# A change to a kernel

A Trainium2 kernel in raw Bass. Each change is traced through the code before it is run; then its result is given, and at the end why.

## The inputs

From the reference program:

~~~python
kernel_name = 'mk_gps_d2_gnn_r32_f13a30'
~~~

The reference program's inputs, by name, type and shape:

~~~text
x: float32 [3125, 256]
src: int32 [50000]
dst: int32 [50000]
edge_weight: float32 [50000]
L0_gnn_weight: float32 [256, 256]
L0_mix_W_qk: float32 [2, 256, 256]
L0_mix_b_qk: float32 [2, 256]
L0_mix_W_v: float32 [256, 256]
L0_mix_b_v: float32 [256]
L0_mix_gamma: float32 [256]
L0_mix_beta: float32 [256]
L0_ffn_router_w: float32 [32, 256]
L0_ffn_router_b: float32 [32]
L0_ffn_W1: float32 [32, 256, 64]
L0_ffn_b1: float32 [32, 64]
L0_ffn_W2: float32 [32, 64, 256]
L0_ffn_b2: float32 [32, 256]
L1_gnn_W_in: float32 [256, 256]
L1_gnn_b_in: float32 [256]
L1_gnn_W_agg: float32 [3, 256, 256]
L1_gnn_W_self: float32 [3, 256, 256]
L1_gnn_b_hid: float32 [3, 256]
L1_gnn_W_out: float32 [256, 256]
L1_gnn_b_out: float32 [256]
L1_mix_W_qkv: float32 [256, 768]
L1_mix_b_qkv: float32 [768]
L1_mix_W_out: float32 [256, 256]
L1_mix_b_out: float32 [256]
L1_ffn_Wr: float32 [256, 8]
L1_ffn_br: float32 [8]
L1_ffn_W1: float32 [8, 256, 512]
L1_ffn_b1: float32 [8, 512]
L1_ffn_W2: float32 [8, 512, 256]
L1_ffn_b2: float32 [8, 256]
L1_ffn_gamma: float32 [256]
L1_ffn_beta: float32 [256]
~~~

## The kernel

This version passes the check below. Parts that the changes do not touch are left out, as marked.

~~~python
from contextlib import ExitStack
import concourse.bass as bass
from concourse import mybir
F32 = mybir.dt.float32
BF16 = mybir.dt.bfloat16
I32 = mybir.dt.int32
U32 = mybir.dt.uint32
ALU = mybir.AluOpType
ACT = mybir.ActivationFunctionType
AX = mybir.AxisListType.X
P = 128
N, D, E = 3125, 256, 50000
KD = D // P
T = -(-N // P)
TAIL = N - (T - 1) * P
NP = T * P
EC = -(-E // P)
EREST = E - (EC - 1) * P
U = 32
NT = -(-((E + T * (P - 1)) // P) // U) * U
RING = 16
MRING = 8
SLOTS = 4
AHEAD = 4
AW = D + 1
EX, H0 = 32, 64
FT = -(-((N + EX * (P - 1)) // P) // 8) * 8
EX1, H1 = 8, 512
J1 = 2 * H1 // P
EPS = 1e-5
CAPACITY = float(-(-N * 5 // (4 * EX1)))
CH = [(c * 512, min(512, N - c * 512)) for c in range(-(-N // 512))]
CHP = [(c * 512, min(512, NP - c * 512)) for c in range(-(-NP // 512))]
TG = [(0, 8), (8, 8), (16, 6), (22, 3)]
def gps_kernel(nc, x, src, dst, edge_weight, gnn0_W, mix0_Wqk, mix0_bqk, mix0_Wv, mix0_bv, mix0_gamma,
# ... lines 36 to 38 left out
    records_d = nc.dram_tensor("records_d", [P, NT, 3], F32).ap()
    rows_d = nc.dram_tensor("rows_d", [NP, D], F32).ap()
    xs_d = nc.dram_tensor("xs_d", [FT * P, D], F32).ap()
    ys_d = nc.dram_tensor("ys_d", [FT * P, D], F32).ap()
    with ExitStack() as ctx:
        def sb(name, shape, dt=F32):
            return ctx.enter_context(nc.sbuf_tensor(name, shape, dt))
        sems = {}
        def sem(name):
            if name not in sems:
                sems[name] = ctx.enter_context(nc.semaphore(name))
            return sems[name]
        x_sb = sb("x_sb", [P, T, D])
        rows = sb("rows", [P, T, D])
        xT = sb("xT", [P, KD, NP])
        hT = sb("hT", [P, KD, NP])
        vals = sb("vals", [P, T, D])
# ... lines 56 to 73 left out
        ones = sb("ones", [P, P])
# ... lines 75 to 78 left out
        stats = sb("stats", [P, T, 6])
# ... lines 80 to 82 left out
        banks = [ctx.enter_context(nc.psum_tensor(f"bank{i}", [P, 512], F32)) for i in range(8)]
        def cols(a, n):
            return small[:, a:a + n]
# ... lines 86 to 88 left out
        kmax, ksum, kinv = cols(240, 2), cols(242, 2), cols(244, 2)
# ... lines 90 to 96 left out
        EP = EC + 1
# ... lines 98 to 101 left out
        EQ = EP // 4
# ... lines 103 to 140 left out
        WT = oh[:, :, :].rearrange("p a b -> p (a b)").rearrange("p (w k n) -> p w k n", w=2, k=KD)
# ... lines 142 to 153 left out
        def pt(ap):
            return ap.rearrange("(t p) d -> p t d", p=P)
        def kp(ap):
            return ap.rearrange("(k p) n -> p k n", p=P)
        def row(ap):
            return ap.rearrange("(a n) -> a n", a=1)
        def tw(t):
            return P if t < T - 1 else TAIL
        @block.sync
        def _(sp):
# ... lines 164 to 169 left out
            sp.wait_ge(sem("x_pad_set"), 1)
            sp.dma_start(x_sb[:, 0:T - 1, :], pt(x[0:(T - 1) * P, :])).then_inc(sem("x_loaded"), 16)
            sp.dma_start(x_sb[0:TAIL, T - 1, :], x[(T - 1) * P:N, :]).then_inc(sem("x_loaded"), 16)
            w = sem("w_block0")
            sp.dma_start(W0V[:, :, 0:D], kp(gnn0_W)).then_inc(w, 16)
            sp.dma_start(W0V[:, :, D:2 * D], kp(mix0_Wv)).then_inc(w, 16)
            sp.dma_start(Wk, kp(mix0_Wqk[1])).then_inc(w, 16)
            sp.dma_start(Wq, kp(mix0_Wqk[0])).then_inc(w, 16)
            sp.dma_start(colb[:, 0:2], mix0_bqk[1].rearrange("(k p) -> p k", p=P), allow_slow_non_contiguous=True).then_inc(w, 16)
            sp.dma_start(colb[:, 2:4], mix0_bqk[0].rearrange("(k p) -> p k", p=P), allow_slow_non_contiguous=True).then_inc(w, 16)
            sp.dma_start(colb[:, 4:6], mix0_gamma.rearrange("(k p) -> p k", p=P), allow_slow_non_contiguous=True).then_inc(w, 16)
            sp.dma_start(colb[:, 6:8], mix0_beta.rearrange("(k p) -> p k", p=P), allow_slow_non_contiguous=True).then_inc(w, 16)
            sp.dma_start(bcast[:, :], row(mix0_bv).to_broadcast([P, D])).then_inc(w, 16)
            sp.dma_start(rw, ffn0_rw).then_inc(w, 16)
            sp.dma_start(rowb[0:1, 0:EX], row(ffn0_rb)).then_inc(w, 16)
            for a, n in TG:
                sp.wait_ge(sem("rows_ready"), a + n)
                sp.dma_start(pt(rows_d)[:, a:a + n, :], rows[:, a:a + n, :]).then_inc(sem("rows_stored"), 16)
            sp.wait_ge(sem("sort_part0"), 16 * (8 * (EC // U) + EC % U))
            for q in (1, 2, 3):
                sp.wait_ge(sem(f"sort_part{q}"), 16 + 16 * 8 * (EC // U))
            sp.dma_start(recs[:, 0:NT, :], records_d).then_inc(sem("recs_loaded"), 16)
            sp.wait_ge(sem("acc_zero"), 1)
            xs_flat = xs_d.rearrange("(p a) d -> p (a d)", p=P)
# ... lines 194 to 200 left out
            def load_tile(n, s):
                e = sp.value_load(eidx[32:33, bass.ds(n, 1)], min_val=0, max_val=EX - 1)
                f = sem(f"f_loaded{s % 4}")
                sp.dma_start(f_w1[:, s % 4], ffn0_W1[bass.ds(e, 1)].rearrange("a (k p) n -> p (a k) n", p=P)).then_inc(f, 16)
                sp.dma_start(f_w2[:, s, :], ffn0_W2[bass.ds(e, 1)].rearrange("a p n -> (a p) n")).then_inc(f, 16)
# ... lines 206 to 221 left out
            for l in range(3):
# ... lines 223 to 228 left out
                for a, n in TG:
                    sp.wait_ge(sem("rows_ready"), (l + 1) * T + a + n)
                    sp.dma_start(pt(rows_d)[:, a:a + n, :], rows[:, a:a + n, :]).then_inc(sem("rows_stored"), 16)
            sp.wait_ge(sem("lin_taken"), 7 * T)
            sp.dma_start(top[:, 64:80].rearrange("p (k e) -> p k e", e=EX1), kp(ffn1_Wr)).then_inc(sem("wr_loaded"), 16)
            sp.dma_start(rowb[0:1, 512:520], row(ffn1_br)).then_inc(sem("wr_loaded"), 16)
# ... lines 235 to 238 left out
            for k in range(2):
# ... lines 240 to 243 left out
                sp.dma_start(colb[:, k * J1 // 2:(k + 1) * J1 // 2],
                             ffn1_b1[bass.ds(e, 1)].rearrange("a (j p) -> p (a j)", p=P),
                             allow_slow_non_contiguous=True).then_inc(w, 16)
                sp.dma_start(rowb[0:1, k * D:(k + 1) * D], ffn1_b2[bass.ds(e, 1)]).then_inc(w, 16)
            for c in range(9):
                sp.wait_ge(sem("out_ready"), c + 1)
                a, n = 3 * c, 3 if c < 8 else 0
                if n:
                    sp.dma_start(pt(out[a * P:(a + n) * P, :]), vals[:, a:a + n, :]).then_inc(sem("out_stored"), 16)
                else:
                    sp.dma_start(out[a * P:N, :], vals[0:TAIL, a, :]).then_inc(sem("out_stored"), 16)
            sp.wait_ge(sem("out_stored"), 16 * 9)
            sp.wait_ge(sem("rows_stored"), 16 * 4 * len(TG))
        @block.gpsimd
        def _(pool):
            c = sem("consts")
            nc.gpsimd.iota(iota[:, :], pattern=[[1, P]], base=0, channel_multiplier=0,
                           allow_small_or_imprecise_dtypes=True).then_inc(c, 1)
            pool.wait_ge(c, 1)
            nc.gpsimd.iota(iotaT, pattern=[[1, NT]], base=0, channel_multiplier=0,
                           allow_small_or_imprecise_dtypes=True).then_inc(c, 1)
            pool.wait_ge(c, 2)
            nc.gpsimd.iota(rowid[:, :], pattern=[[0, 1]], base=0, channel_multiplier=1,
                           allow_small_or_imprecise_dtypes=True).then_inc(c, 1)
            nc.gpsimd.memset(ones[:, :], 1.0).then_inc(c, 1)
            nc.gpsimd.memset(ident[:, :], 0.0).then_inc(c, 1)
            pool.wait_ge(c, 5)
            nc.gpsimd.affine_select(out=ident[:, :], in_=ident[:, :], compare_op=ALU.not_equal, fill=1.0, base=0,
                                    pattern=[[-1, P]], channel_multiplier=1).then_inc(c, 1)
            nc.gpsimd.affine_select(out=tri[:, :], in_=ones[:, :], compare_op=ALU.is_gt, fill=0.0, base=0,
                                    pattern=[[1, P]], channel_multiplier=-1).then_inc(c, 1)
            nc.gpsimd.tensor_scalar(rowok[:, :], rowid[:, :], float(TAIL), None, ALU.is_lt).then_inc(c, 1)
            copied = sem("sort_copied")
            def fill(h, j):
                nc.gpsimd.tensor_copy(idx[:, 8 * h:8 * h + 8], addr[:, bass.ds(j, 8)]).then_inc(copied, 1)
                nc.gpsimd.tensor_copy(srt[:, 8 * h:8 * h + 8, :], edge[:, bass.ds(j, 8), :]).then_inc(copied, 1)
            def scatter(u, rows_n, part):
                pool.indirect_dma_start(records_d.rearrange("p t c -> (p t) c"),
                                        bass.IndirectOffsetOnAxis(ap=idx[0:rows_n, u:u + 1], axis=0),
                                        srt[0:rows_n, u, :], None).then_inc(sem(f"sort_part{part}"), 16)
# ... lines 284 to 291 left out
            with pool.Fori(0, EC // U) as it:
                for q in range(4):
                    if q == 3:
                        pool.wait_ge(sem("edge_slots"), it + 2)
                    pool.wait_ge(sem(f"sort_part{(q + 1) % 4}"), it * 128 + (128 if q == 3 else 16))
                    fill((q + 1) % 4, it * U + 8 * q + 8)
                    pool.wait_ge(copied, it * 8 + (2 * q + 2))
# ... lines 299 to 304 left out
            def gathers(a):
                pool.wait_ge(sem("rows_stored"), 16 * len(TG) * (a + 1))
                with pool.Fori(0, NT // U) as it:
                    for q in range(U // 8):
                        pool.wait_ge(sem("gather_idx"), it * (U // 8) + (a * NT // 8 + q + 1))
                        for u in range(8 * q, 8 * q + 8):
                            if u % 4 == 0:
                                pool.wait_ge(sem("product"), it * U + (a * NT + u + 4 + U - RING))
                                pool.sem_inc(sem("turn"))
                            pool.indirect_dma_start(g[:, u % RING, 0:D], None, rows_d,
                                                    bass.IndirectOffsetOnAxis(ap=idx[:, u:u + 1], axis=0))\
                                .then_inc(sem(f"gathered{u % RING}"), 16)
                pool.wait_ge(sem("product"), U + (a + 1) * NT)
                pool.sem_inc(sem("agg_gathered"))
            gathers(0)
            pool.wait_ge(sem("zeros_stored"), 64)
            pool.wait_ge(sem("pos_ready"), 1)
            for t in range(T):
                pool.indirect_dma_start(xs_d, bass.IndirectOffsetOnAxis(ap=posI[0:tw(t), t:t + 1], axis=0),
                                        rows[0:tw(t), t, :], None).then_inc(sem("tokens_scattered"), 16)
            with pool.Fori(0, FT // 4) as it:
                for s in range(4):
                    pool.wait_ge(sem("f_y_ready"), it * 4 + (s + 3))
                    pool.sem_inc(sem("turn"))
                    pool.dma_start(ys_d[bass.ds((it * 4 + s) * P, P), :], f_y[:, s, :]).then_inc(sem(f"f_stored{s}"), 16)
            for s in range(4):
                pool.wait_ge(sem(f"f_stored{s}"), 16 * FT // 4)
            for t in range(T):
                pool.indirect_dma_start(vals[0:tw(t), t, :], None, ys_d,
                                        bass.IndirectOffsetOnAxis(ap=posI[0:tw(t), t:t + 1], axis=0))\
                    .then_inc(sem("tokens_back"), 16)
            for a in range(1, 4):
                gathers(a)
        @block.scalar
        def _(act):
            step = [0]
            def link(ins):
                step[0] += 1
                ins.then_inc(sem("act_step"), 1)
                act.wait_ge(sem("act_step"), step[0])
            def sqrt_of(k):
                act.wait_ge(sem("var_ready"), k + 1)
                nc.scalar.sqrt(ln[:, 1, :], ln[:, 0, :]).then_inc(sem("sqrt_ready"), 1)
            def take_transposed(s, dest, relu=False, rows_stage=None):
                for t in range(T + 2):
                    if t < T:
                        act.wait_ge(sem("tr_done"), s * T + t + 1)
                        nc.scalar.activation(dest[:, :, t * P:(t + 1) * P],
                                             banks[t % 2][:, 0:2 * P].rearrange("p (k n) -> p k n", k=KD),
                                             ACT.Relu if relu else ACT.Copy).then_inc(sem("tr_taken"), 1)
                    if rows_stage is not None and t >= 2:
                        act.wait_ge(sem("lin_done"), rows_stage * T + t - 1)
                        nc.scalar.copy(rows[:, t - 2, :], banks[4 + t % 2][:, 0:D]).then_inc(sem("lin_taken"), 1)
                        act.wait_ge(sem("lin_taken"), rows_stage * T + t - 1)
                        act.sem_inc(sem("rows_ready"), 1)
            def take_linearT(first, chunks, dest, bias):
                for e in range(KD):
                    for c, (a, n) in enumerate(chunks):
                        i = e * len(chunks) + c
                        act.wait_ge(sem("lt_done"), first + i + 1)
                        nc.scalar.activation(dest[:, e, a:a + n], banks[2 + i % 2][:, 0:n], ACT.Identity,
                                             bias=bias[:, e:e + 1]).then_inc(sem("lt_taken"), 1)
            def indices(a, it, parts):
                for q in parts:
                    act.wait_ge(sem("product"), it * U + (a * NT + 8 * q + 8))
                    nc.scalar.copy(idx[:, 8 * (q % 4):8 * (q % 4) + 8], recs[:, bass.ds(it * U + 8 * q, 8), 0])\
                        .then_inc(sem("gather_idx"), 1)
            def link_loop(ins, name, k, n, i):
                ins.then_inc(sem(name), 1)
                act.wait_ge(sem(name), k * n + (i + 1))
            def mix_first(k):
                act.wait_ge(sem("m_kv_done"), k + 1)
                nc.scalar.copy(s_x, xT[:, :, bass.ds(k * P, P)]).then_inc(sem("m_x"), 1)
                act.wait_ge(sem("m_proj"), k + 1)
                link_loop(nc.scalar.activation(s_junk, banks[2][:, 0:D], ACT.Copy, accum_out=m1[:, 0:1]), "m_link", k, 3, 0)
                link_loop(nc.scalar.mul(m1[:, 1:2], m1[:, 0:1], -1.0 / D), "m_link", k, 3, 1)
                nc.scalar.activation(s_k2, banks[2][:, 0:D], ACT.Square, bias=m1[:, 1:2],
                                     accum_out=m1[:, 2:3]).then_inc(sem("m_square"), 1)
                nc.scalar.copy(s_v, banks[2][:, D:2 * D])
                act.wait_ge(sem("m_scale"), k + 1)
                link_loop(nc.scalar.mul(s_k2, s_k2, m1[:, 4:5]), "m_link", k, 3, 2)
                nc.scalar.square(s_k4, s_k2).then_inc(sem("m_k4"), 1)
            def mix_second(k):
                act.wait_ge(sem("n_mixed"), k + 1)
                act.wait_ge(sem("n_scale"), k + 1)
                nc.scalar.copy(s_x, xT[:, :, bass.ds(k * P, P)]).then_inc(sem("n_x"), 1)
                act.wait_ge(sem("n_proj"), k + 1)
                link_loop(nc.scalar.activation(s_junk, banks[2][:, 0:D], ACT.Copy, accum_out=m1[:, 0:1]), "n_alink", k, 3, 0)
# ... lines 393 to 400 left out
            def self_rows(l, k):
                act.wait_ge(sem("self_taken"), k + (l * T + 1))
                nc.scalar.copy(s_h, hT[:, :, bass.ds(k * P, P)]).then_inc(sem("self_x"), 1)
            def beside(l, k):
                if l > 0:
                    self_rows(l, k)
                if l == 0:
                    mix_first(k)
                elif l == 1:
                    mix_second(k)
            def layer(l):
                last = NT // U - 1
                indices(l + 1, 0, (0, 1))
                with act.Fori(0, last) as it:
                    indices(l + 1, it, (2, 3))
                    beside(l, it * 2)
                    indices(l + 1, it, (4, 5))
                    beside(l, it * 2 + 1)
                indices(l + 1, last, (2, 3))
                beside(l, last * 2)
# ... lines 421 to 424 left out
            for k in range(KD):
                nc.scalar.activation(hT[:, k, 0:N], hT[:, k, 0:N], ACT.Exp, bias=kmax[:, k:k + 1],
                                     accum_out=ksum[:, k:k + 1]).then_inc(sem("exp_ready"), 1)
            for t in range(T):
                act.wait_ge(sem("et_done"), t + 1)
# ... lines 430 to 448 left out
            take_transposed(1, xT)
            act.wait_ge(sem("lin_taken"), 3 * T)
            w = sem("w_gnn1")
            act.dma_start(Wio[:, 0], kp(gnn1_Win)).then_inc(w, 16)
            act.dma_start(Wio[:, 1], kp(gnn1_Wout)).then_inc(w, 16)
            for l in range(3):
                act.dma_start(Was[:, l, :, 0:D], kp(gnn1_Wagg[l])).then_inc(w, 16)
                act.dma_start(Was[:, l, :, D:2 * D], kp(gnn1_Wself[l])).then_inc(w, 16)
            act.dma_start(colb[:, 8:10], gnn1_bin.rearrange("(k p) -> p k", p=P), allow_slow_non_contiguous=True).then_inc(w, 16)
            act.dma_start(colb[:, 10:12], mix1_bqkv[2 * D:3 * D].rearrange("(k p) -> p k", p=P), allow_slow_non_contiguous=True).then_inc(w, 16)
            def take_xT(n, b):
                act.wait_ge(sem("f_xt_done"), n + 1)
                act.wait_ge(sem("f_h_done"), n + 1)
                nc.scalar.copy(f_xT[:, b], banks[b][:, 0:2 * P].rearrange("p (k n) -> p k n", k=KD))\
                    .then_inc(sem("f_xt_taken"), 1)
            def take_h(n, b):
                act.wait_ge(sem("f_h_done"), n + 3)
                act.wait_ge(sem("f_o_done"), n + 1)
                nc.scalar.activation(f_h[:, b, :], banks[2 + b][0:H0, 0:P], ACT.Relu).then_inc(sem("f_h_taken"), 1)
            def load_x(n, s):
                act.dma_start(f_x[:, s, :], xs_d[bass.ds(n * P, P), :]).then_inc(sem(f"f_x_loaded{s}"), 16)
# ... lines 470 to 511 left out
            sqrt_of(3)
            take_transposed(6, xT)
            act.wait_ge(sem("rt_exp"), 1)
            nc.scalar.activation(top[0:1, 16:24], top[0:1, 8:16], ACT.Exp).then_inc(sem("rt_exp_done"), 1)
            act.wait_ge(sem("rt_exp"), 2)
            nc.scalar.activation(top[0:1, 16:24], top[0:1, 8:16], ACT.Exp).then_inc(sem("rt_exp_done"), 1)
            act.wait_ge(sem("rt_exp"), 3)
            nc.scalar.activation(top[0:1, 50:52], top[0:1, 48:50], ACT.Exp).then_inc(sem("rt_exp_done"), 1)
            act.wait_ge(sem("w_ffn1"), 160)
            i = 0
            for c in range(9):
                n = 384 if c < 8 else P
                for j in range(J1):
                    act.wait_ge(sem("h1_done"), i + 1)
                    if j == 0 and c >= 2:
                        act.wait_ge(sem("y1_done"), 3 * (c - 1))
                    nc.scalar.activation(gel[:, c % 2, j, 0:n], banks[i % 4][:, 0:n], ACT.Gelu,
                                         bias=colb[:, j:j + 1]).then_inc(sem("h1_taken"), 1)
                    i += 1
        @block.vector
        def _(dve):
            step = [0]
            V = nc.vector
            def link(ins):
                step[0] += 1
                ins.then_inc(sem("dve_step"), 1)
                dve.wait_ge(sem("dve_step"), step[0])
            def layer_norm(k, source, dest, ready, after=None):
                for t in range(T):
                    last = V.bn_stats(stats[:, t, :], source[:, t, :])
                link(last)
                for t in range(T):
                    last = V.bn_aggr(mv[:, t, :], stats[:, t, :])
                link(last)
                V.tensor_scalar(ln[:, 0, :], mv[:, :, 1], EPS, None, ALU.add).then_inc(sem("var_ready"), 1)
                dve.wait_ge(sem("sqrt_ready"), k + 1)
                link(V.reciprocal(ln[:, 2, :], ln[:, 1, :]))
                newton(ln[:, 2, :], ln[:, 0, :], ln[:, 3, :])
                for t in range(T + 4):
                    if t < T:
                        V.tensor_scalar(dest[:, t, :], source[:, t, :], mv[:, t, 0:1], ln[:, 2, t:t + 1],
                                        ALU.subtract, ALU.mult).then_inc(sem(ready), 1)
                    if after and t >= 4:
                        after(t - 4)
            def newton(r, v, tmp):
                link(V.tensor_tensor(tmp, r, r, ALU.mult))
                link(V.tensor_tensor(tmp, tmp, v, ALU.mult))
                link(V.tensor_scalar(tmp, tmp, -0.5, 1.5, ALU.mult, ALU.add))
                link(V.tensor_tensor(r, r, tmp, ALU.mult))
            V.memset(zero_row, 0.0).then_inc(sem("zero_row"), 1)
            V.memset(srcI[:, EC - 1:EC], T * P).then_inc(sem("edge_pad_set"), 1)
            V.memset(dstI[:, EC - 1:EC], 0).then_inc(sem("edge_pad_set"), 1)
            V.memset(wE[:, EC - 1:EC], 0.0).then_inc(sem("edge_pad_set"), 1)
            V.memset(x_sb[:, T - 1, :], 0.0).then_inc(sem("x_pad_set"), 1)
            link(V.memset(recs[:, :, :], 0.0))
            V.memset(recs[:, :, 1], -1.0).then_inc(sem("recs_empty"), 1)
# ... lines 568 to 582 left out
            def slots_of(nb, pre, total, k):
                dve.wait_ge(sem("bin_counts"), k + 1)
                link(V.tensor_scalar(cntI[:, 0:nb], total, float(P - 1), None, ALU.add))
                link(V.tensor_scalar(cntI[:, 0:nb], cntI[:, 0:nb], 7, None, ALU.logical_shift_right))
                link(V.tensor_copy(cnt[:, 0:nb], cntI[:, 0:nb]))
                link(V.tensor_tensor_scan(endt[:, 0:nb], ones[:, 0:nb], cnt[:, 0:nb], 0.0, ALU.mult, ALU.add))
                link(V.tensor_tensor(off[:, 0:nb], endt[:, 0:nb], cnt[:, 0:nb], ALU.subtract))
                link(V.tensor_scalar(off[:, 0:nb], off[:, 0:nb], float(P), -1.0, ALU.mult, ALU.add))
                link(V.tensor_tensor(off[:, 0:nb], off[:, 0:nb], pre, ALU.add))
# ... lines 592 to 617 left out
            for t in range(T):
                b = banks[4 + t % 2]
                dve.wait_ge(sem("lin_done"), t + 1)
                V.tensor_copy(rows[:, t, :], b[:, 0:D]).then_inc(sem("rows_ready"), 1)
                V.tensor_tensor(vals[:, t, :], b[:, D:2 * D], bcast[:, :], ALU.add).then_inc(sem("lin_taken"), 1)
            dve.wait_ge(sem("lin_taken"), T)
            dve.sem_inc(sem("v_bias_used"))
            dve.wait_ge(sem("lt_taken"), KD * len(CH))
            for k in range(KD):
                last = V.tensor_reduce(kmax[:, k:k + 1], hT[:, k, 0:N], AX, ALU.max, negate=True)
# ... lines 628 to 647 left out
            for t in range(T):
                dve.wait_ge(sem("lin_done"), T + t + 1)
                V.tensor_tensor(x_sb[:, t, :], x_sb[:, t, :], banks[4 + t % 2][:, 0:D], ALU.add)\
                    .then_inc(sem("lin_taken"), 1)
            def row_matrices(a, slot, tiles, done):
                m = oh[:, slot:slot + AHEAD, :]
                ins = V.tensor_tensor(m, iota[:, :].unsqueeze(1).to_broadcast([P, AHEAD, P]),
                                      recs[:, tiles, 1].unsqueeze(2).to_broadcast([P, AHEAD, P]), ALU.is_equal)
                if a == 0:
                    ins.then_inc(sem("matrix_01"), 1)
                    dve.wait_ge(sem("matrix_01"), done)
                    ins = V.tensor_tensor(m, m, recs[:, tiles, 2].unsqueeze(2).to_broadcast([P, AHEAD, P]), ALU.mult)
                ins.then_inc(sem("row_matrix"), 1)
            def sum_products(a, it, u):
                if u % AHEAD == 0:
                    row_matrices(a, (u + AHEAD) % MRING, bass.ds(it * U + (u + AHEAD), AHEAD),
                                 it * (U // AHEAD) + (u // AHEAD + 2))
                tile = dve.value_load(bins[:, bass.ds(it * U + u, 1)]).with_bounds(min_val=0, max_val=T)
                if u % 2 == 0:
                    dve.wait_ge(sem("product"), it * U + (a * NT + u + 2 + U))
                dve.wait_ge(sem("summed"), it * U + (a * NT + u + SLOTS))
                to = acc[:, bass.ds(tile, 1), :].rearrange("p a b -> p (a b)")
                V.tensor_tensor(to, to, banks[4 + u % SLOTS][:, 0:AW], ALU.add).then_inc(sem("summed"), 1)
            def start_sums(a):
                dve.wait_ge(sem("rows_stored"), 16 * len(TG) * (a + 1))
                V.memset(g[:, :, D:AW], 1.0).then_inc(sem("g_ones"), 1)
                row_matrices(a, 0, slice(0, AHEAD), 1)
            def take_self(k):
                dve.wait_ge(sem("self_done"), k[1])
                V.tensor_tensor(vals[:, bass.ds(k[0], 1), :].rearrange("p a b -> p (a b)"), banks[3][:, D:2 * D],
                                bcast[:, :], ALU.add).then_inc(sem("self_taken"), 1)
# ... lines 679 to 703 left out
            def link_loop(ins, name, k, n, i):
                ins.then_inc(sem(name), 1)
                dve.wait_ge(sem(name), k * n + (i + 1))
            def layer_sums(l):
                start_sums(l + 1)
                last = NT // U - 1
                with dve.Fori(0, last) as it:
                    for u in range(U):
                        beside(l, it * 2 + u // 16, u % 16)
                        sum_products(l + 1, it, u)
                for u in range(U):
                    if u < 16:
                        beside(l, last * 2, u)
                    sum_products(l + 1, last, u)
                dve.wait_ge(sem("summed"), (l + 2) * NT + SLOTS)
            dve.wait_ge(sem("recs_loaded"), 16)
            dve.wait_ge(sem("zeros_stored"), 64)
            start_sums(0)
            with dve.Fori(0, NT // U) as it:
                for u in range(U):
                    sum_products(0, it, u)
            dve.wait_ge(sem("summed"), NT + SLOTS)
            link(V.tensor_tensor(x_sb[:, :, :], x_sb[:, :, :], acc[:, 0:T, 0:D], ALU.add))
            dve.wait_ge(sem("rows_stored"), 16 * len(TG))
            def take_logits(t):
                dve.wait_ge(sem("lin_done"), 2 * T + t + 1)
                V.tensor_copy(r_lg[:, t, :], banks[4 + t % 2][:, 0:EX]).then_inc(sem("lin_taken"), 1)
            layer_norm(1, x_sb, rows, "normed", after=take_logits)
            dve.wait_ge(sem("lin_taken"), 3 * T)
            for t in range(T):
                last = V.max(out=r_m8[:, t, :], in_=r_lg[:, t, :])
# ... lines 735 to 741 left out
            link(V.tensor_scalar(r_oh[:, :, T - 1], r_oh[:, :, T - 1], rowok[:, :], None, ALU.mult))
            V.tensor_reduce(rowtot[:, 0:EX], r_oh, AX, ALU.add).then_inc(sem("edge_rowtot"), 1)
            link(V.memset(r_msk, 1.0))
            link(V.memset(r_msk[:, :, 0], 0.0))
# ... lines 746 to 771 left out
            def select(s, e):
                V.tensor_scalar(f_sel[:, s, :], f_row, e, None, ALU.is_equal).then_inc(sem("f_selected"), 1)
            def take_y(n, s, stored):
                dve.wait_ge(sem("f_o_done"), n + 3)
                if stored is not None:
                    dve.wait_ge(sem(f"f_stored{s}"), stored)
                V.tensor_scalar(f_y[:, s, :], banks[4 + s % 2][:, 0:D], 0.0, None, ALU.max)\
                    .then_inc(sem("f_y_ready"), 1)
            for s in range(4):
                select(s, f_exp[:, s:s + 1])
            dve.sem_inc(sem("f_y_ready"), 2)
            for n in range(4):
                take_y(n, n, None)
                select(n, f_exp[:, n + 4:n + 5])
            with dve.Fori(0, FT // 4 - 2) as it:
                for s in range(4):
                    take_y(it * 4 + (s + 4), s, it * 16 + 16)
                    select(s, f_exp[:, bass.ds(it * 4 + (s + 8), 1)])
            for n in range(FT - 4, FT):
                take_y(n, n % 4, 16 * (n // 4))
                if n + 4 < FT:
                    select(n % 4, f_exp[:, n + 4:n + 5])
            dve.wait_ge(sem("w_gnn1"), 10 * 16)
            for k in range(KD):
                V.tensor_scalar(b_in[:, k, :], ones[:, :], colb[:, 8 + k:9 + k], None, ALU.mult).then_inc(sem("b_in_ready"), 1)
            dve.wait_ge(sem("fold_done"), 4)
            V.tensor_copy(gbias, banks[6][:, 0:D]).then_inc(sem("gbias_ready"), 1)
            dve.wait_ge(sem("bhid_loaded"), 16)
            link(V.tensor_tensor(bcast[:, :], bcast[:, :], banks[6][:, D:2 * D], ALU.add))
            dve.sem_inc(sem("bhid_used"), 1)
            dve.wait_ge(sem("gbias_ready"), 1)
            dve.wait_ge(sem("tokens_back"), 16 * T)
            link(V.tensor_tensor(x_sb[:, 0:T - 1, :], x_sb[:, 0:T - 1, :], vals[:, 0:T - 1, :], ALU.add))
            link(V.tensor_tensor(x_sb[0:TAIL, T - 1, :], x_sb[0:TAIL, T - 1, :], vals[0:TAIL, T - 1, :], ALU.add))
            def rows_out(t):
                dve.wait_ge(sem("lin_done"), 3 * T + t + 1)
                V.tensor_tensor(rows[:, t, :], banks[4 + t % 2][:, 0:D], gbias, ALU.add).then_inc(sem("lin_taken"), 1)
                dve.wait_ge(sem("lin_taken"), 3 * T + t + 1)
                dve.sem_inc(sem("rows_ready"), 1)
            layer_norm(2, x_sb, rows, "normed", after=rows_out)
            dve.sem_inc(sem("self_taken"), 1)
            dve.wait_ge(sem("rows_ready"), 2 * T)
            for l in range(3):
                dve.wait_ge(sem("normed"), (3 + l) * T)
                link(V.memset(accF[:, :], 0.0))
                dve.wait_ge(sem("bhid_used"), 1) if l == 0 else dve.wait_ge(sem("bhid_loaded"), 16 * (l + 1))
                if l == 1:
                    dve.wait_ge(sem("kn_sqrt"), 1)
                    link(V.tensor_scalar(kn[:, 2:4], kn[:, 2:4], 1e-12, None, ALU.max))
                    link(V.reciprocal(kn[:, 0:2], kn[:, 2:4]))
                    link(V.tensor_scalar(kn[:, 0:2], kn[:, 0:2], float(N) ** -0.5, None, ALU.mult))
                    for k in range(KD):
                        V.tensor_scalar(kvs[:, k, :], kv[:, k, :], kn[:, k:k + 1], None, ALU.mult)\
                            .then_inc(sem("kv_scaled"), 1)
                layer_sums(l)
                if l == 0:
                    dve.wait_ge(sem("kv_closed"), 1)
                    for k in range(KD):
                        V.tensor_copy(kv[:, k, :], banks[k][:, 0:D]).then_inc(sem("kv_saved"), 1)
                        V.tensor_copy(kn[:, k:k + 1], banks[k][:, D:AW]).then_inc(sem("kv_saved"), 1)
                    dve.wait_ge(sem("kv_saved"), 2 * KD)
                    dve.sem_inc(sem("kn_ready"), 1)
                    link(V.tensor_scalar(invdeg, acc[:, 0:T, D], 1.0, None, ALU.max))
                    link(V.reciprocal(invdeg, invdeg))
                for t in range(T + 4):
                    if t < T:
                        V.scalar_tensor_tensor(rows[:, t, :], acc[:, t, 0:D], invdeg[:, t:t + 1], vals[:, t, :],
                                               ALU.mult, ALU.add).then_inc(sem("normed"), 1)
                    if l == 2 and t >= 4:
                        dve.wait_ge(sem("lin_done"), 6 * T + t - 3)
                        V.tensor_tensor(x_sb[:, t - 4, :], x_sb[:, t - 4, :], banks[4 + t % 2][:, 0:D], ALU.add)\
                            .then_inc(sem("lin_taken"), 1)
            dve.wait_ge(sem("lin_taken"), 7 * T)
            dve.wait_ge(sem("tr_done"), 6 * T)
            layer_norm(3, x_sb, rows, "normed")
            dve.wait_ge(sem("tr_taken"), 7 * T)
            for k in range(KD):
                link(V.tensor_reduce(kmax[:, k:k + 1], xT[:, k, 0:N], AX, ALU.add))
            V.tensor_scalar(ksum, kmax, 1.0 / N, None, ALU.mult).then_inc(sem("mean_ready"), 1)
            lg, e8, p8 = top[0:1, 0:8], top[0:1, 8:16], top[0:1, 16:24]
            s1, s2, s3, v8 = top[0:1, 24:25], top[0:1, 25:26], top[0:1, 32:40], top[0:1, 40:48]
            dve.wait_ge(sem("route_done"), 1)
            dve.wait_ge(sem("wr_loaded"), 32)
            link(V.tensor_tensor(lg, banks[7][0:1, 0:EX1], rowb[0:1, 512:520], ALU.add))
            def softmax8(k):
                link(V.tensor_reduce(s1, lg, AX, ALU.max))
                V.tensor_scalar(e8, lg, s1, None, ALU.subtract).then_inc(sem("rt_exp"), 1)
                dve.wait_ge(sem("rt_exp_done"), k)
                link(V.tensor_reduce(s1, p8, AX, ALU.add))
                link(V.reciprocal(s2, s1))
                link(V.tensor_scalar(p8, p8, s2, None, ALU.mult))
            softmax8(1)
            link(V.tensor_scalar(s3, p8, float(N), None, ALU.mult))
            link(V.tensor_scalar(v8, s3, CAPACITY, None, ALU.is_gt))
            link(V.reciprocal(s3, s3))
            link(V.tensor_scalar(s3, s3, CAPACITY, -1.0, ALU.mult, ALU.add))
            link(V.tensor_tensor(s3, s3, v8, ALU.mult))
            link(V.tensor_scalar(s3, s3, 1.0, None, ALU.add))
            link(V.tensor_tensor(lg, p8, s3, ALU.mult))
            softmax8(2)
            link(V.max(out=v8, in_=p8))
            link(V.max_index(out=eidx[0:1, 8:16].bitcast(U32), in_max=v8, in_values=p8))
            link(V.tensor_copy(top[0:1, 56:64], eidx[0:1, 8:16].bitcast(U32)))
# ... lines 875 to 890 left out
            for c in range(9):
# ... lines 892 to 916 left out
                link(V.tensor_tensor(v, v, wB[:, 0:D].unsqueeze(1).to_broadcast([P, b - a, D]), ALU.add))
                V.tensor_tensor(v, v, x_sb[:, a:b, :], ALU.add).then_inc(sem("out_ready"), 1)
        @block.tensor
        def _(pe):
            mm, tr = nc.tensor.matmul, nc.tensor.transpose
            def transpose(s, t):
                pe.wait_ge(sem("normed"), s * T + t + 1)
                if s * T + t >= 2:
                    pe.wait_ge(sem("tr_taken"), s * T + t - 1)
                for k in range(KD):
                    last = tr(banks[t % 2][:, k * P:(k + 1) * P], rows[:, t, k * P:(k + 1) * P], ident[:, :])
                last.then_inc(sem("tr_done"), 1)
            def transposes(s):
                for t in range(T):
                    transpose(s, t)
            def transposes_and_linear(s, s2, source, W, n, bias=None):
                for t in range(T + 2):
                    if t < T:
                        transpose(s, t)
                    if t >= 2:
                        pe.wait_ge(sem("tr_taken"), s * T + t - 1)
                        linear_tile(s2, t - 2, source, W, n, bias)
            def linear_tile(s, t, source, W, n, bias=None):
                pe.wait_ge(sem("lin_taken"), s * T + max(t - 1, 0)) if s or t >= 2 else None
                o = banks[4 + t % 2][:, 0:n]
                if bias is not None:
                    mm(o, ones[0:1, :], bias, start=True, stop=False)
                for k in range(KD):
                    last = mm(o, source[:, k, t * P:(t + 1) * P], W[:, k, 0:n],
                              start=k == 0 and bias is None, stop=k == KD - 1)
                last.then_inc(sem("lin_done"), 1)
            def linear(s, source, W, n, bias=None):
                for t in range(T):
                    linear_tile(s, t, source, W, n, bias)
            def linearT(first, chunks, W):
                for e in range(KD):
                    for c, (a, n) in enumerate(chunks):
                        i = e * len(chunks) + c
                        if first + i >= 2:
                            pe.wait_ge(sem("lt_taken"), first + i - 1)
                        for k in range(KD):
                            last = mm(banks[2 + i % 2][:, 0:n], W[:, k, e * P:(e + 1) * P], xT[:, k, a:a + n],
                                      start=k == 0, stop=k == KD - 1)
                        last.then_inc(sem("lt_done"), 1)
            def bin_counts(nb, k):
                pe.wait_ge(sem("edge_rowtot"), k + 1)
                mm(banks[7][:, 0:nb], tri[:, :], rowtot[:, 0:nb], start=True, stop=True)
                mm(banks[7][:, 32:32 + nb], ones[:, :], rowtot[:, 0:nb], start=True, stop=True)\
                    .then_inc(sem("bin_counts"), 1)
# ... lines 966 to 968 left out
            pe.wait_ge(sem("w_block0"), 11 * 16)
            pe.wait_ge(sem("tr_taken"), T)
            linear(0, xT, W0V, 2 * D)
            linearT(0, CH, Wk)
            pe.wait_ge(sem("exp_ready"), KD)
            pe.wait_ge(sem("lin_taken"), T)
            for t in range(T + 1):
                if t < T:
# ... lines 977 to 981 left out
                if t >= 1:
                    u = t - 1
                    pe.wait_ge(sem("et_taken"), u + 1)
                    for k in range(KD):
                        last = mm(banks[4 + k][:, 0:D], xt[0:tw(u), u % 2, k, :], vals[0:tw(u), u, :],
                                  start=u == 0, stop=u == T - 1)
                    last.then_inc(sem("lam_done"), 1)
            pe.wait_ge(sem("et_taken"), T)
            for k in range(KD):
                for j in range(KD):
                    last = tr(banks[k][:, j * P:(j + 1) * P], Wq[:, j, k * P:(k + 1) * P], ident[:, :])
                last.then_inc(sem("wqT_done"), 1)
            pe.wait_ge(sem("wqT_taken"), KD)
            pe.wait_ge(sem("bn_ready"), KD)
            pe.wait_ge(sem("lt_taken"), KD * len(CH))
            for j in range(KD):
                for k in range(KD):
                    last = mm(banks[2 + j][:, 0:D], WqT[:, k, j * P:(j + 1) * P], bn[:, k, :],
                              start=k == 0, stop=k == KD - 1)
                last.then_inc(sem("mx_done"), 1)
            for k in range(KD):
                last = mm(banks[6][0:1, 0:D], colb[:, 2 + k:3 + k], bn[:, k, :], start=k == 0, stop=k == KD - 1)
            last.then_inc(sem("mx_done"), 1)
            for k in range(KD):
                last = tr(banks[0][:, k * EX:(k + 1) * EX], rw[:, k * P:(k + 1) * P], ident[0:EX, 0:EX])
            last.then_inc(sem("rwT_done"), 1)
            pe.wait_ge(sem("mx_taken"), KD + 1)
            linear(1, xT, Mx, D, rowb[0:1, 256:512])
            def product(a, it, u):
                pe.wait_ge(sem(f"gathered{u % RING}"), it * (16 * U // RING) + (16 * (a * NT // RING + u // RING + 1)))
                if u % AHEAD == 0:
                    pe.wait_ge(sem("row_matrix"), it * (U // AHEAD) + (a * (NT // AHEAD + 1) + u // AHEAD + 1))
                pe.wait_ge(sem("summed"), it * U + (a * NT + u + 1))
                mm(banks[4 + u % SLOTS][:, 0:AW], oh[:, u % MRING, :], g[:, u % RING, :],
                   start=True, stop=True).then_inc(sem("product"), 1)
            pe.wait_ge(sem("lin_taken"), 2 * T)
            pe.sem_inc(sem("product"), U)
            pe.sem_inc(sem("summed"), SLOTS)
            pe.wait_ge(sem("g_ones"), 1)
            with pe.Fori(0, NT // U) as it:
                for u in range(U):
                    product(0, it, u)
            pe.wait_ge(sem("rwT_taken"), 1)
            transposes_and_linear(1, 2, xT, rwT, EX, rowb[0:1, 0:EX])
            bin_counts(EX, 1)
            pe.sem_inc(sem("f_h_done"), 2)
            pe.sem_inc(sem("f_o_done"), 2)
            pe.wait_ge(sem("lin_taken"), 3 * T)
            def f_transpose(s, loaded):
                pe.wait_ge(sem(f"f_x_loaded{s}"), loaded)
                for k in range(KD):
                    last = tr(banks[s % 2][:, k * P:(k + 1) * P], f_x[:, s, k * P:(k + 1) * P], ident[:, :])
                last.then_inc(sem("f_xt_done"), 1)
            def f_hidden(n, s, loaded):
                pe.wait_ge(sem(f"f_loaded{s % 4}"), loaded)
                pe.wait_ge(sem("f_xt_taken"), n + 1)
                pe.wait_ge(sem("f_selected"), n + 1)
                o = banks[2 + s % 2][0:H0, 0:P]
                mm(o, f_b1, f_sel[:, s % 4, :], start=True, stop=False)
                for k in range(KD):
                    last = mm(o, f_w1[:, s % 4, k, :], f_xT[:, s % 2, k, :], start=False, stop=k == KD - 1)
                last.then_inc(sem("f_h_done"), 1)
            def f_out(n, s):
                pe.wait_ge(sem("f_h_taken"), n + 1)
                pe.wait_ge(sem("f_y_ready"), n + 1)
                o = banks[4 + s % 2][:, 0:D]
                mm(o, f_sel[:, s % 4, :], f_b2, start=True, stop=False)
                mm(o, f_h[:, s % 2, :], f_w2[:, s, :], start=False, stop=True).then_inc(sem("f_o_done"), 1)
            pe.wait_ge(sem("f_parts"), 1)
            f_transpose(0, 16)
# ... lines 1052 to 1137 left out
            def layer_products(l):
                pe.wait_ge(sem("g_ones"), l + 2)
                last = NT // U - 1
                with pe.Fori(0, last) as it:
                    for u in range(U):
                        beside(l, it * 2 + u // 16, u % 16, P)
                        product(l + 1, it, u)
                for u in range(U):
                    if u < 16:
                        beside(l, last * 2, u, TAIL)
                    product(l + 1, last, u)
            pe.wait_ge(sem("zero_row"), 1)
            pe.wait_ge(sem("tr_taken"), 3 * T)
            for c in range(KD):
                mm(banks[c][:, 0:AW], ones[64:65, :], zero_row, start=True, stop=False)
# ... lines 1153 to 1155 left out
            pe.sem_inc(sem("n_mixed_taken"), 1)
            pe.wait_ge(sem("lin_taken"), 4 * T)
            for l in range(3):
                if l == 1:
                    pe.wait_ge(sem("kv_scaled"), KD)
                    for j in range(KD):
                        for k in range(KD):
                            last = tr(banks[j][:, k * P:(k + 1) * P], kvs[:, k, j * P:(j + 1) * P], ident[:, :])
                    last.then_inc(sem("kvT_done"), 1)
                    pe.wait_ge(sem("kvT_taken"), KD)
                    for c in range(KD):
                        for j in range(KD):
                            last = mm(banks[2 + c][:, 0:D], kvT[:, j, c * P:(c + 1) * P], Wo1[:, j, :],
                                      start=j == 0, stop=j == KD - 1)
                    last.then_inc(sem("m2_done"), 1)
                    pe.wait_ge(sem("m2_taken"), KD)
                layer_products(l)
                if l == 0:
                    for c in range(KD):
                        last = mm(banks[c][:, 0:AW], ones[64:65, :], zero_row, start=False, stop=True)
                    last.then_inc(sem("kv_closed"), 1)
                    pe.wait_ge(sem("kv_saved"), 2 * KD)
                if l < 2:
                    transposes_and_linear(3 + l, 4 + l, hT, Was[:, l + 1], D)
                    pe.wait_ge(sem("lin_taken"), (5 + l) * T)
                else:
                    transposes_and_linear(5, 6, hT, Wio[:, 1], D, rowb[0:1, 768:1024])
            transposes(6)
            pe.wait_ge(sem("mean_ready"), 1)
            pe.wait_ge(sem("wr_loaded"), 32)
            for k in range(KD):
                last = mm(banks[7][0:1, 0:EX1], ksum[:, k:k + 1], top[:, 64 + 8 * k:72 + 8 * k], start=k == 0, stop=k == KD - 1)
            last.then_inc(sem("route_done"), 1)
            pe.wait_ge(sem("gates_ready"), 1)
            mm(banks[7][:, 16:18], ones[0:1, :], top[0:1, 52:54], start=True, stop=True).then_inc(sem("gates_spread"), 1)
            pe.wait_ge(sem("w_ffn1"), 160)
            pe.wait_ge(sem("lin_taken"), 7 * T)
            i = 0
            for c in range(9):
                n = 384 if c < 8 else P
                for j in range(J1):
                    if i >= 4:
                        pe.wait_ge(sem("h1_taken"), i - 3)
                    for k in range(KD):
                        last = mm(banks[i % 4][:, 0:n], W1c[:, j * 2 // J1, k, (j % (J1 // 2)) * P:(j % (J1 // 2) + 1) * P],
                                  xT[:, k, c * 384:c * 384 + n], start=k == 0, stop=k == KD - 1)
                    last.then_inc(sem("h1_done"), 1)
                    i += 1
                pe.wait_ge(sem("h1_taken"), i)
                pe.wait_ge(sem("w2_scaled"), J1)
                for s in range(n // P):
                    t = 3 * c + s
                    if t >= 2:
                        pe.wait_ge(sem("y1_taken"), t - 1)
                    o = banks[4 + t % 2][:, 0:D]
                    mm(o, ones[0:1, :], rowb[0:1, 0:D], start=True, stop=False)
                    for j in range(J1):
                        last = mm(o, gel[:, c % 2, j, s * P:(s + 1) * P], W2c[:, j, :], start=False, stop=j == J1 - 1)
                    last.then_inc(sem("y1_done"), 1)
_INS = ['x', 'src', 'dst', 'edge_weight', 'L0_gnn_weight', 'L0_mix_W_qk', 'L0_mix_b_qk', 'L0_mix_W_v', 'L0_mix_b_v',
# ... lines 1216 to 1219 left out
def kernel(**inputs):
# ... lines 1221 to 1226 left out
    for name in _INS:
        a = _np.ascontiguousarray(inputs[name])
        arrays[f"in_{name}"] = a
        args.append(nc.dram_tensor(f"in_{name}", a.shape, _mybir.dt.from_np(a.dtype), kind="ExternalInput").ap())
    args.append(nc.dram_tensor("out_0", (N, D), F32, kind="ExternalOutput").ap())
# ... lines 1232 to 1235 left out
~~~

## The check

Each version is built for the chip and then run in the instruction-level simulator with its race detector on. The run must end, and the outputs must be finite and agree with the reference within bounds. A version can fail by a data race, a semaphore race, a deadlock, NaN or inf, wrong values, a read of memory that it has not written, or a refusal by the build. The simulator fills memory that was never written with NaN and refuses most reads of bytes that still belong to an earlier tile.

## Change 1, to the kernel above

~~~diff
--- before.py
+++ after.py
@@ -330,9 +330,11 @@
             for s in range(4):
                 pool.wait_ge(sem(f"f_stored{s}"), 16 * FT // 4)
             for t in range(T):
+                if t >= RING:
+                    pool.wait_ge(sem("x_added"), t - RING + 1)
                 pool.indirect_dma_start(vals[0:tw(t), t, :], None, ys_d,
                                         bass.IndirectOffsetOnAxis(ap=posI[0:tw(t), t:t + 1], axis=0))\
-                    .then_inc(sem("tokens_back"), 16)
+                    .then_inc(sem(f"gathered{t % RING}"), 16)
             for a in range(1, 4):
                 gathers(a)
         @block.scalar
@@ -536,10 +538,11 @@
                 step[0] += 1
                 ins.then_inc(sem("dve_step"), 1)
                 dve.wait_ge(sem("dve_step"), step[0])
-            def layer_norm(k, source, dest, ready, after=None):
-                for t in range(T):
-                    last = V.bn_stats(stats[:, t, :], source[:, t, :])
-                link(last)
+            def layer_norm(k, source, dest, ready, after=None, have_stats=False):
+                if not have_stats:
+                    for t in range(T):
+                        last = V.bn_stats(stats[:, t, :], source[:, t, :])
+                    link(last)
                 for t in range(T):
                     last = V.bn_aggr(mv[:, t, :], stats[:, t, :])
                 link(last)
@@ -800,15 +803,21 @@
             link(V.tensor_tensor(bcast[:, :], bcast[:, :], banks[6][:, D:2 * D], ALU.add))
             dve.sem_inc(sem("bhid_used"), 1)
             dve.wait_ge(sem("gbias_ready"), 1)
-            dve.wait_ge(sem("tokens_back"), 16 * T)
-            link(V.tensor_tensor(x_sb[:, 0:T - 1, :], x_sb[:, 0:T - 1, :], vals[:, 0:T - 1, :], ALU.add))
-            link(V.tensor_tensor(x_sb[0:TAIL, T - 1, :], x_sb[0:TAIL, T - 1, :], vals[0:TAIL, T - 1, :], ALU.add))
+            for t in range(T + 1):
+                if t < T:
+                    dve.wait_ge(sem(f"gathered{t % RING}"), 16 * (NT // RING + t // RING + 1))
+                    xt_ = x_sb[0:tw(t), t, :]
+                    V.tensor_tensor(xt_, xt_, vals[0:tw(t), t, :], ALU.add).then_inc(sem("x_added"), 1)
+                if t >= 1:
+                    dve.wait_ge(sem("x_added"), t)
+                    last = V.bn_stats(stats[:, t - 1, :], x_sb[:, t - 1, :])
+            link(last)
             def rows_out(t):
                 dve.wait_ge(sem("lin_done"), 3 * T + t + 1)
                 V.tensor_tensor(rows[:, t, :], banks[4 + t % 2][:, 0:D], gbias, ALU.add).then_inc(sem("lin_taken"), 1)
                 dve.wait_ge(sem("lin_taken"), 3 * T + t + 1)
                 dve.sem_inc(sem("rows_ready"), 1)
-            layer_norm(2, x_sb, rows, "normed", after=rows_out)
+            layer_norm(2, x_sb, rows, "normed", after=rows_out, have_stats=True)
             dve.sem_inc(sem("self_taken"), 1)
             dve.wait_ge(sem("rows_ready"), 2 * T)
             for l in range(3):
@@ -833,21 +842,24 @@
                     dve.sem_inc(sem("kn_ready"), 1)
                     link(V.tensor_scalar(invdeg, acc[:, 0:T, D], 1.0, None, ALU.max))
                     link(V.reciprocal(invdeg, invdeg))
-                for t in range(T + 4):
+                for t in range(T + 5):
                     if t < T:
                         V.scalar_tensor_tensor(rows[:, t, :], acc[:, t, 0:D], invdeg[:, t:t + 1], vals[:, t, :],
                                                ALU.mult, ALU.add).then_inc(sem("normed"), 1)
-                    if l == 2 and t >= 4:
+                    if l == 2 and 4 <= t < T + 4:
                         dve.wait_ge(sem("lin_done"), 6 * T + t - 3)
                         V.tensor_tensor(x_sb[:, t - 4, :], x_sb[:, t - 4, :], banks[4 + t % 2][:, 0:D], ALU.add)\
                             .then_inc(sem("lin_taken"), 1)
+                    if l == 2 and t >= 5:
+                        dve.wait_ge(sem("lin_taken"), 6 * T + t - 4)
+                        last = V.bn_stats(stats[:, t - 5, :], x_sb[:, t - 5, :])
+            link(last)
             dve.wait_ge(sem("lin_taken"), 7 * T)
             dve.wait_ge(sem("tr_done"), 6 * T)
-            layer_norm(3, x_sb, rows, "normed")
-            dve.wait_ge(sem("tr_taken"), 7 * T)
-            for k in range(KD):
-                link(V.tensor_reduce(kmax[:, k:k + 1], xT[:, k, 0:N], AX, ALU.add))
-            V.tensor_scalar(ksum, kmax, 1.0 / N, None, ALU.mult).then_inc(sem("mean_ready"), 1)
+            layer_norm(3, x_sb, rows, "normed", have_stats=True)
+            dve.wait_ge(sem("col_sums"), 1)
+            for k in range(KD):
+                V.tensor_scalar(ksum[:, k:k + 1], banks[6 + k][:, 0:1], 1.0 / N, None, ALU.mult).then_inc(sem("mean_ready"), 1)
             lg, e8, p8 = top[0:1, 0:8], top[0:1, 8:16], top[0:1, 16:24]
             s1, s2, s3, v8 = top[0:1, 24:25], top[0:1, 25:26], top[0:1, 32:40], top[0:1, 40:48]
             dve.wait_ge(sem("route_done"), 1)
@@ -1008,7 +1020,9 @@
             pe.wait_ge(sem("mx_taken"), KD + 1)
             linear(1, xT, Mx, D, rowb[0:1, 256:512])
             def product(a, it, u):
-                pe.wait_ge(sem(f"gathered{u % RING}"), it * (16 * U // RING) + (16 * (a * NT // RING + u // RING + 1)))
+                tokens = 0 if a == 0 else len(range(u % RING, T, RING))
+                pe.wait_ge(sem(f"gathered{u % RING}"),
+                           it * (16 * U // RING) + (16 * (a * NT // RING + u // RING + 1 + tokens)))
                 if u % AHEAD == 0:
                     pe.wait_ge(sem("row_matrix"), it * (U // AHEAD) + (a * (NT // AHEAD + 1) + u // AHEAD + 1))
                 pe.wait_ge(sem("summed"), it * U + (a * NT + u + 1))
@@ -1180,8 +1194,13 @@
                     pe.wait_ge(sem("lin_taken"), (5 + l) * T)
                 else:
                     transposes_and_linear(5, 6, hT, Wio[:, 1], D, rowb[0:1, 768:1024])
-            transposes(6)
-            pe.wait_ge(sem("mean_ready"), 1)
+            for t in range(T):
+                transpose(6, t)
+                for k in range(KD):
+                    last = mm(banks[6 + k][:, 0:1], rows[0:tw(t), t, k * P:(k + 1) * P], ones[0:tw(t), 0:1],
+                              start=t == 0, stop=t == T - 1)
+            last.then_inc(sem("col_sums"), 1)
+            pe.wait_ge(sem("mean_ready"), KD)
             pe.wait_ge(sem("wr_loaded"), 32)
             for k in range(KD):
                 last = mm(banks[7][0:1, 0:EX1], ksum[:, k:k + 1], top[:, 64 + 8 * k:72 + 8 * k], start=k == 0, stop=k == KD - 1)
~~~

### Trace

**Step 1. Inventory, in diff order.**
- Pool token gathers: these now increment `gathered{t % RING}` instead of `tokens_back`. From t = 16 they wait on the new semaphore `x_added`.
- `layer_norm`: `have_stats` skips the `bn_stats` loop and its link.
- DVE token add: one add per tile with `x_added`, and `bn_stats` one tile behind. `layer_norm(2, ...)` uses those stats.
- DVE layer loop: runs to T + 5, with `bn_stats` one tile behind the final adds when l == 2.
- DVE mean: the `tr_taken` wait and two reductions of xT go. `ksum` now comes from banks 6 and 7 after `col_sums`, with one `mean_ready` increment per k.
- PE `product`: wait values grow by `tokens`.
- PE: stage 6 transposes are interleaved with column-sum matmuls into banks 6 and 7. The `mean_ready` wait becomes KD.

**Step 2. Constants.** N = 3125 gives T = 25 and TAIL = 53. (50000 + 25·127)/128 rounds up to 416 under U = 32, so NT = 416 and NT // RING = 26.

**Step 3. Ring semaphore values on the token path.** After `gathers(0)` each ring semaphore holds 16·26 = 416. Are all of these landed before the first token gather? `pool.wait_ge(sem("product"), U + (a + 1) * NT)` waits for every product, and each product waited for its gather. Token 0 brings `gathered0` to 432, and DVE waits 16·(26 + 0 + 1) = 432. Token 16 brings it to 448, and DVE waits 16·(26 + 1 + 1) = 448. Token 24 uses semaphore 8, also 448.

**Step 4. Can two token DMAs share one semaphore in flight?** The Trainium skill's DMA page warns that two DMAs in flight on one semaphore let early engine completions satisfy the first wait. Token 16 follows `wait_ge(sem("x_added"), 1)`. The add of tile 0 raised that after DVE saw 432 on `gathered0`. Token 24 needs `x_added` 9, hence tile 8 added after 432 on `gathered8`. Only one is outstanding per semaphore.

**Step 5. Hand-over to `gathers(1)`.** Do its increments meet a DVE token wait? It waits `rows_stored` 16·4·2 = 128. SP stores the second set only after `rows_ready` reaches 50, which `rows_out` raises inside `layer_norm(2)`, after every token wait. That chain closes the overlap.

**Step 6. Product waits.** For a = 1, u = 0, it = 0: tokens = len(range(0, 25, 16)) = 2, so the wait is 16·(26 + 0 + 1 + 2) = 464, which is 416 + 32 + 16. For u = 9: tokens = 1, wait 448 = 416 + 16 + 16. For u = 31 in trip 12: slot 15, one token, 12·32 + 16·(26 + 1 + 1 + 1) = 848 = 16·(52 + 1). For a = 3, slot 0, last trip, u = 16: 384 + 16·(78 + 1 + 1 + 2) = 1696 = 16·(104 + 2). For a = 0 tokens are 0, and token DMAs come after all of those products.

**Step 7. Does the `x_added` wait create a cycle?** Pool at t = 16 needs DVE past `w_gnn1`, `fold_done`, `bhid_loaded` and `gbias_ready`. The old DVE stood behind those same waits before `tokens_back`, and Pool's next work is `gathers(1)`, which already needs later DVE work. Sixteen gathers are issued unconditionally, so DVE's first add is fed. No printed line still waits on `tokens_back`.

**Step 8. Stats for layer_norm 2.** At t = 1 DVE adds tile 1, waits `x_added` 1, and reads tile 0. At t = 25 it waits 25 and reads tile 24. The same-engine read-after-write therefore has a semaphore. Tile 24 adds 53 partitions while `bn_stats` reads 128; the others hold the same x_sb contents the old `bn_stats` read, initialised by the memset. `link(last)` covers the last `bn_stats` before `bn_aggr`, and the VectorE queue is strict FIFO. Each `vals` tile is read only after its gather's full count.

**Step 9. Stats for layer_norm 3.** At l = 2, t = 5: the add of tile 1 is issued, then `lin_taken` 6T + 1 guards tile 0. At t = 28 the last add is tile 24. At t = 29 the add is skipped, and the wait is 6T + 25 for tile 24. `stats` was last read by `bn_aggr` of norm 2, which was linked. The old adds kept their bank parity, 4 + t % 2, and their PE pacing. For l = 0 and 1 the extra trip does nothing.

**Step 10. Column-sum matmuls.** lhsT is rows [tw, 128] and rhs is ones [tw, 1], giving [128, 1]: the column sums of the normalised rows, the same quantity as summing xT over 0:N. t = 24 takes 53 rows and excludes the padding. `transpose(6, t)` waits `normed` 6T + t + 1 first, so rows is written. `ones` is filled in the constants and is fp32.

Are the accumulators disturbed? `start` at t = 0 clears one bank each, 6 and 7. The interleaved transposes write banks 0 and 1. The PSUM page says bits clear per bank and quadrant, so separate banks keep separate groups.

**Step 11. Previous users of banks 6 and 7.** They were product slots 2 and 3. DVE waits `summed` (l + 2)·NT + SLOTS before the last normed stage, long before norm 3 raises `normed` past 6T. Linear stage 6 uses banks 4 and 5 only. Afterwards DVE reads both banks following `col_sums`, attached to the last matmul; matmuls complete in order. The route matmul rewrites bank 7 only after `mean_ready` 2, which also covers both ksum columns.

**Step 12. What did the removed `tr_taken` 7T wait protect?** PE's FFN1 matmuls read xT, and formerly `mean_ready` implied that ACT had finished it. Now PE has `gates_ready`, `w_ffn1` and `lin_taken`. ACT raises `rt_exp_done` from exponentials queued after `take_transposed(6, xT)`, and its queue is strict FIFO. DVE waits for it in `softmax8` before route selection. The expert-indexed weight loads, `w_ffn1`, follow from `eidx`, written after `softmax8(2)`. The line raising `gates_ready` is left out, but the loads' register index is read from `eidx`, so SP's wait for `eidx`, likely in the lines left out, carries the order. Banks 0 and 1, drained by ACT and reused in FFN1, are covered likewise.

**Step 13. Could something overwrite rows while the last column sum reads it?** The aliases of W1c, W2c and gel are left out. Their printed loads are addressed by routed experts, and routing follows `route_done`, after PE's column sums; `gel` is written after `w_ffn1`. No printed writer of rows comes earlier.

**Step 14. Numerics and legality.** The mean is an fp32 matmul sum scaled by 1/N, so only rounding differs. DVE reads PSUM as its one tensor input. `last` is bound before each link.

**Step 15. Weighing.** No count disagrees, and no access is left unordered in the printed lines. The riskiest new access is PE's read of xT without the old wait, closed by `dve.wait_ge(sem("rt_exp_done"), k)` ahead of expert selection. Next is the shared ring semaphore, closed by the `x_added` wait. The forecast is a pass, with residual risk in the omitted lines.

Verdict before the run: it passes the check (chance of passing: 87 in 100).

### Result

The version passed the check.

## Why change 1 passed

A near version failed with a semaphore race:

~~~text
SemaphoreRace: DVE (I-4682) waits for semaphore $139 gathered0 >= 432, which can be met by Pool (I-1078) (incremented it to 432) and also by Pool (I-1126) (incremented it to 448): on hardware the wait may pass after either.
~~~

From that version to this one:

~~~diff
--- before.py
+++ after.py
@@ -331,4 +331,6 @@
                 pool.wait_ge(sem(f"f_stored{s}"), 16 * FT // 4)
             for t in range(T):
+                if t >= RING:
+                    pool.wait_ge(sem("x_added"), t - RING + 1)
                 pool.indirect_dma_start(vals[0:tw(t), t, :], None, ys_d,
                                         bass.IndirectOffsetOnAxis(ap=posI[0:tw(t), t:t + 1], axis=0))\
~~~

The place most easily broken is the reuse of sixteen `gathered{t % RING}` semaphores for twenty-five token gathers. `gathers(0)` leaves each at 16·26 = 416. Token 0 raises `gathered0` to 432 and token 16 raises it to 448, while DVE's first add waits for 432.

The near version lacks `pool.wait_ge(sem("x_added"), t - RING + 1)`. Its message names that wait, `gathered0 >= 432`, and two Pool increments, I-1078 to 432 and I-1126 to 448. By the counts these are tokens 0 and 16: 416 + 16 = 432 and 432 + 16 = 448. The DMA skill page gives the reason: engines finish independently, so early completions of a later DMA can fill the count of an earlier one.

With the line, token 16 needs `x_added` 1, raised by the add that follows the 432 wait. Token 24 needs 9, raised after tile 8's wait on `gathered8`. So one token DMA at most is outstanding per semaphore.

The later users agree: the `tokens` term is 2 for slots 0 to 8 and 1 for slots 9 to 15, and `gathers(1)` starts only at `rows_stored` 128, which needs `rows_ready` 50, after every token wait.

The trace in hindsight. The forecast was right. Step 4 decided it: it asked whether two token DMAs can share a semaphore in flight and closed that with the `x_added` wait, exactly the line the near version lacks. Steps 3, 5 and 6 complete the case; 432, 448, 464, 848 and 1696 recount correctly. Some clauses are inexact, without effect on the verdict. Step 5 says that SP stores the second set only after `rows_ready` reaches 50, but its four stores wait for 33, 41, 47 and 50, and only the full `rows_stored` 128 needs 50. Step 13 speaks of printed loads of W1c and W2c, but only the bias loads of `ffn1_b1` and `ffn1_b2` are printed.

Step 12 rested partly on left-out lines: the line raising `gates_ready` and the start of the FFN1 weight loads. Step 13 did too, for the aliases and other writers of `rows`. The pass settles both doubts for the simulator only; a chip was not run.

To carry over. When DMAs of a new stream reuse a ring of semaphores and a consumer waits for the first one's full count alone, not for the total, check that each slot's second DMA is ordered after that wait, or after the first one's increments, and that every later wait on the ring includes the added increments.
